# A change to a kernel

A Trainium2 kernel in raw Bass. Each change is traced through the code before it is run; then its result is given, and at the end why.

## The inputs

From the reference program:

~~~python
kernel_name = 'mk_gnn_resnorm_d2_gnn_r64_6af5fe'
~~~

The reference program's inputs, by name, type and shape:

~~~text
x: float32 [512, 128]
src: int32 [16896]
dst: int32 [16896]
edge_type_3: int32 [16896]
edge_weight: float32 [16896]
L0_gnn_conv1_wih: float32 [512, 128]
L0_gnn_conv1_whh: float32 [512, 128]
L0_gnn_conv1_bih: float32 [512]
L0_gnn_conv1_bhh: float32 [512]
L0_gnn_conv1_wl: float32 [128, 128]
L0_gnn_conv1_bl: float32 [128]
L0_gnn_conv1_wr: float32 [128, 128]
L0_gnn_conv2_wih: float32 [512, 128]
L0_gnn_conv2_whh: float32 [512, 128]
L0_gnn_conv2_bih: float32 [512]
L0_gnn_conv2_bhh: float32 [512]
L0_gnn_conv2_wl: float32 [128, 128]
L0_gnn_conv2_bl: float32 [128]
L0_gnn_conv2_wr: float32 [128, 128]
L1_gnn_weight: float32 [3, 128, 128]
~~~

## The kernel

This version passes the check below.

~~~python
from contextlib import ExitStack
import numpy as np
import concourse.bass as bass
from concourse import mybir
F32 = mybir.dt.float32
F16 = mybir.dt.float16
I32 = mybir.dt.int32
ACT = mybir.ActivationFunctionType
ALU = mybir.AluOpType
P = 128
H_SCALE = 2.0 ** 8
W_SCALE = 2.0 ** 7
G_SCALE = H_SCALE * W_SCALE
EPS = 1e-5
WARM = 6
GATE_I, GATE_F, GATE_G, GATE_O = range(4)
BANKS = ((GATE_I, GATE_F), (GATE_G, GATE_O))
def build_program(nc, x, src, dst, rel, edge_w, wih, whh, bih, bhh, wl, bl, wr, rgcn_w, out):
    N, C = x.shape
    E = src.shape[0]
    T = E // N
    NR = rgcn_w.shape[0]
    K = N // P
    G = 4 * C
    HN = N // 2
    UN = 3
    IT = T // UN
    SLOTS = UN * K
    TILES = E // P
    ET = TILES // SLOTS
    assert C == P and T % UN == 0 and TILES % SLOTS == 0 and N == 512
    gate_table = [nc.dram_tensor(f"gate_table{l}", (N, 2 * G), F16, kind="Internal").ap() for l in range(2)]
    msg_table = nc.dram_tensor("msg_table", (N, NR * C), F32, kind="Internal").ap()
    msg_rows = msg_table.rearrange("n (r c) -> (n r) c", c=C)
    with ExitStack() as ctx:
        def sb(name, shape, dt):
            return ctx.enter_context(nc.sbuf_tensor(name, shape, dt))
        def sem(name):
            return ctx.enter_context(nc.semaphore(name))
        def pair(name):
            return [sem(f"{name}_{h}") for h in range(2)]
        gates = ctx.enter_context(nc.psum_tensor("gates", [P, 2, 2, 2 * HN], F32))
        work = ctx.enter_context(nc.psum_tensor("work", [P, 4, 512], F32))
        gate_bank = [gates[:, b // 2, b % 2, :] for b in range(4)]
        table_bank = [gate_bank, [work[:, b, :] for b in (0, 1, 3, 2)]]
        x_nodes = sb("x_nodes", [P, K, C], F32)
        wih_rows = [sb(f"wih_rows{l}", [P, 4, C], F32) for l in range(2)]
        whh_rows = [sb(f"whh_rows{l}", [P, 4, C], F32) for l in range(2)]
        lin_rows = sb("lin_rows", [P, 4, C], F32)
        bias_in = sb("bias_in", [1, 2, 2, G], F32)
        bias_sum = sb("bias_sum", [1, 2, G], F32)
        bias_hi = sb("bias_hi", [1, 2, G], F16)
        bias_lo = sb("bias_lo", [1, 2, G], F16)
        bl1_col = sb("bl1_col", [P, 1], F32)
        bl2_row = sb("bl2_row", [1, C], F32)
        rgcn_sb = sb("rgcn_sb", [P, NR, C], F32)
        src_by_node = sb("src_by_node", [P, K, T], I32)
        src_steps = sb("src_steps", [P, T, K], I32)
        src_edges = sb("src_edges", [P, TILES], I32)
        dst_edges = sb("dst_edges", [P, TILES], I32)
        rel_edges = sb("rel_edges", [P, TILES], I32)
        norm_edges = sb("norm_edges", [P, TILES], F32)
        dst_f = sb("dst_f", [P, TILES], F32)
        msg_index = sb("msg_index", [P, TILES], I32)
        index_now = sb("index_now", [P, SLOTS], I32)
        ident = sb("ident", [P, P], F32)
        ident_scaled = sb("ident_scaled", [P, P], F16)
        ones_row = sb("ones_row", [1, P], F32)
        ones16 = sb("ones16", [1, P], F16)
        zeros16 = sb("zeros16", [P, 512], F16)
        node_iota_i = sb("node_iota_i", [P, N], I32)
        node_iota = sb("node_iota", [P, N], F16)
        xT = sb("xT", [P, N], F32)
        wihT = [sb(f"wihT{l}", [P, G], F32) for l in range(2)]
        whh_hi = [sb(f"whh_hi{l}", [P, G], F16) for l in range(2)]
        whh_lo = [sb(f"whh_lo{l}", [P, G], F16) for l in range(2)]
        linT = sb("linT", [P, 4, C], F32)
        table_sb = sb("table_sb", [P, K, 2, G], F16)
        rows = sb("rows", [P, SLOTS, 2, G], F16)
        act_g = sb("act_g", [P, 2, HN], F32)
        act_if = sb("act_if", [P, 2, 2 * HN], F32)
        act_o = sb("act_o", [P, 2, HN], F32)
        tanh_c = sb("tanh_c", [P, 2, HN], F32)
        prod_ig = sb("prod_ig", [P, 2, HN], F32)
        prod_fc = sb("prod_fc", [P, 2, HN], F32)
        cell = sb("cell", [P, 2, HN], F32)
        h_full = sb("h_full", [P, 2, HN], F32)
        h_hi = sb("h_hi", [P, 2, HN], F16)
        h_lo = sb("h_lo", [P, 2, HN], F16)
        h1T = sb("h1T", [P, N], F32)
        y = sb("y", [P, K, C], F32)
        stats = sb("stats", [P, K, 6], F32)
        mean_var = sb("mean_var", [P, K, 2], F32)
        var_eps = sb("var_eps", [P, K], F32)
        std = sb("std", [P, K], F32)
        rstd = sb("rstd", [P, K], F32)
        x2 = sb("x2", [P, K, C], F32)
        x2T = sb("x2T", [P, N], F32)
        table2_sb = sb("table2_sb", [P, K, NR * C], F32)
        edge_rows = sb("edge_rows", [P, SLOTS, C], F32)
        msg_hi = sb("msg_hi", [P, SLOTS, C], F16)
        msg_lo = sb("msg_lo", [P, SLOTS, C], F16)
        dst_onehot = sb("dst_onehot", [P, SLOTS, N], F16)
        aggT = sb("aggT", [P, N], F32)
        result = sb("result", [P, K, C], F32)
        x_loaded = sem("x_loaded")
        wih_loaded = [sem(f"wih_loaded{l}") for l in range(2)]
        whh_loaded = [sem(f"whh_loaded{l}") for l in range(2)]
        bias_loaded = [sem(f"bias_loaded{l}") for l in range(2)]
        src_loaded = sem("src_loaded")
        lin_loaded = sem("lin_loaded")
        bl_loaded = sem("bl_loaded")
        rgcn_loaded = sem("rgcn_loaded")
        edges_loaded = sem("edges_loaded")
        ident_ready = sem("ident_ready")
        ident16_ready = sem("ident16_ready")
        iota_ready = sem("iota_ready")
        index_ready = sem("index_ready")
        edge_ready = sem("edge_ready")
        bias_ready = sem("bias_ready")
        turned = sem("turned")
        turned_act = sem("turned_act")
        turned_dve = sem("turned_dve")
        whh_ready = sem("whh_ready")
        lin_ready = sem("lin_ready")
        warm_ready = sem("warm_ready")
        projected = sem("projected")
        table_hi = sem("table_hi")
        table_lo = sem("table_lo")
        table_stored = sem("table_stored")
        rows_in = [sem(f"rows_in{s}") for s in range(SLOTS)]
        rows_free = pair("rows_free")
        index_staged = sem("index_staged")
        held = sem("held")
        gates0 = pair("gates0")
        gates1 = pair("gates1")
        if_ready = pair("if_ready")
        g_ready = pair("g_ready")
        o_ready = pair("o_ready")
        ig_ready = pair("ig_ready")
        fc_ready = pair("fc_ready")
        c_ready = pair("c_ready")
        tanh_ready = pair("tanh_ready")
        h_hi_ready = pair("h_hi_ready")
        h_full_ready = pair("h_full_ready")
        h_lo_ready = pair("h_lo_ready")
        sage_done = sem("sage_done")
        h1T_ready = sem("h1T_ready")
        ln = sem("ln")
        ln_std = sem("ln_std")
        x2_ready = sem("x2_ready")
        x2_turned = sem("x2_turned")
        x2T_ready = sem("x2T_ready")
        msg_projected = sem("msg_projected")
        msg_taken = sem("msg_taken")
        msg_stored = sem("msg_stored")
        msg_free = sem("msg_free")
        msg_hi_ready = sem("msg_hi_ready")
        msg_lo_ready = sem("msg_lo_ready")
        onehot_ready = sem("onehot_ready")
        agg_done = sem("agg_done")
        aggT_ready = sem("aggT_ready")
        agg_turned = sem("agg_turned")
        result_ready = sem("result_ready")
        result_stored = sem("result_stored")
        block = ctx.enter_context(nc.Block())
        @block.sync
        def _(sp):
            sp.dma_start(x_nodes[:, :, :], x.rearrange("(k p) c -> p k c", p=P)).then_inc(x_loaded, 16)
            sp.dma_start(bias_in[:, 0, 0, :], bih[0].rearrange("(a g) -> a g", a=1)).then_inc(bias_loaded[0], 16)
            sp.dma_start(whh_rows[0][:, :, :], whh[0].rearrange("(g p) c -> p g c", p=P)).then_inc(whh_loaded[0], 16)
            sp.dma_start(src_by_node[:, :, :], src.rearrange("(k p t) -> p k t", p=P, k=K)).then_inc(src_loaded, 16)
            sp.dma_start(wih_rows[1][:, :, :], wih[1].rearrange("(g p) c -> p g c", p=P)).then_inc(wih_loaded[1], 16)
            sp.dma_start(whh_rows[1][:, :, :], whh[1].rearrange("(g p) c -> p g c", p=P)).then_inc(whh_loaded[1], 16)
            sp.dma_start(bias_in[:, 1, 0, :], bih[1].rearrange("(a g) -> a g", a=1)).then_inc(bias_loaded[1], 16)
            sp.dma_start(bias_in[:, 1, 1, :], bhh[1].rearrange("(a g) -> a g", a=1)).then_inc(bias_loaded[1], 16)
            for l in range(2):
                sp.dma_start(lin_rows[:, 2 * l, :], wl[l]).then_inc(lin_loaded, 16)
                sp.dma_start(lin_rows[:, 2 * l + 1, :], wr[l]).then_inc(lin_loaded, 16)
            sp.dma_start(bl1_col[:, :], bl[0].rearrange("(p a) -> p a", a=1)).then_inc(bl_loaded, 16)
            sp.dma_start(bl2_row[:, :], bl[1].rearrange("(a c) -> a c", a=1)).then_inc(bl_loaded, 16)
            for k in range(K):
                sp.wait_ge(table_lo, k + 1)
                sp.dma_start(gate_table[0][k * P:(k + 1) * P, :],
                             table_sb[:, k, :, :].rearrange("p a g -> p (a g)")).then_inc(table_stored, 16)
            sp.dma_start(rgcn_sb[:, :, :], rgcn_w.rearrange("r i o -> i r o")).then_inc(rgcn_loaded, 16)
            for buf, a in ((src_edges, src), (dst_edges, dst), (rel_edges, rel), (norm_edges, edge_w)):
                sp.dma_start(buf[:, :], a.rearrange("(p t) -> p t", p=P)).then_inc(edges_loaded, 16)
            for k in range(K):
                sp.wait_ge(table_lo, K + k + 1)
                sp.dma_start(gate_table[1][k * P:(k + 1) * P, :],
                             table_sb[:, k, :, :].rearrange("p a g -> p (a g)")).then_inc(table_stored, 16)
            for k in range(K):
                sp.wait_ge(msg_taken, k + 1)
                sp.dma_start(msg_table[k * P:(k + 1) * P, :], table2_sb[:, k, :]).then_inc(msg_stored, 16)
            for k in range(K):
                sp.wait_ge(result_ready, k + 1)
                sp.dma_start(out[k * P:(k + 1) * P, :], result[:, k, :]).then_inc(result_stored, 16)
            sp.wait_ge(result_stored, 16 * K)
        @block.gpsimd
        def _(pool):
            def hold(semaphore, value):
                pool.wait_ge(semaphore, value)
                pool.sem_inc(held, 1)
            def stage(j, indices, staged):
                pool.tensor_copy(index_now[:, j * K:(j + 1) * K], indices).then_inc(index_staged, 1)
                hold(index_staged, staged)
            pool.memset(ident[:, :], 0.0).then_inc(ident_ready, 1)
            pool.wait_ge(ident_ready, 1)
            pool.affine_select(out=ident[:, :], in_=ident[:, :], compare_op=ALU.not_equal, fill=1.0, base=0,
                               pattern=[[-1, P]], channel_multiplier=1).then_inc(ident_ready, 1)
            pool.iota(node_iota_i[:, :], pattern=[[1, N]], base=0, channel_multiplier=0).then_inc(iota_ready, 1)
            for h in range(2):
                pool.sem_inc(rows_free[h], UN)
            pool.sem_inc(msg_lo_ready, SLOTS)
            pool.wait_ge(index_ready, 1)
            for l in range(2):
                pool.wait_ge(table_stored, 16 * K * (l + 1))
                with pool.Fori(0, IT) as i:
                    for j in range(UN):
                        for h in range(2):
                            hold(rows_free[h], i * UN + (l * T + j + 1))
                        stage(j, src_steps[:, bass.ds(i * UN + j, 1), :].rearrange("p t k -> p (t k)"),
                              i * UN + (l * T + j + 1))
                        for s in range(j * K, (j + 1) * K):
                            pool.indirect_dma_start(
                                rows[:, s, :, :].rearrange("p a g -> p (a g)"), None, gate_table[l],
                                bass.IndirectOffsetOnAxis(index_now[:, s:s + 1], axis=0)).then_inc(rows_in[s], 16)
            pool.wait_ge(edge_ready, 2)
            pool.wait_ge(msg_stored, 16 * K)
            with pool.Fori(0, ET) as i:
                for j in range(UN):
                    hold(msg_lo_ready, i * SLOTS + (j + 1) * K)
                    stage(j, msg_index[:, bass.ds(i * SLOTS + j * K, K)], i * UN + (2 * T + j + 1))
                    for s in range(j * K, (j + 1) * K):
                        pool.indirect_dma_start(
                            edge_rows[:, s, :], None, msg_rows,
                            bass.IndirectOffsetOnAxis(index_now[:, s:s + 1], axis=0)).then_inc(rows_in[s], 16)
        @block.scalar
        def _(act):
            act.dma_start(wih_rows[0][:, :, :], wih[0].rearrange("(g p) c -> p g c", p=P)).then_inc(wih_loaded[0], 16)
            act.dma_start(bias_in[:, 0, 1, :], bhh[0].rearrange("(a g) -> a g", a=1)).then_inc(bias_loaded[0], 16)
            act.preload_act_table(ACT.Sigmoid)
            def take(group, dest):
                act.wait_ge(turned, group + 1)
                act.activation(dest, work[:, group % 4, :], ACT.Copy).then_inc(turned_act, 1)
            def table_parts(l):
                if l == 1:
                    act.wait_ge(table_stored, 16 * K)
                for k in range(K):
                    act.wait_ge(projected, l * K + k + 1)
                    act.activation(table_sb[:, k, 0, :], table_bank[l][k], ACT.Copy).then_inc(table_hi, 1)
            take(0, xT[:, :])
            table_parts(0)
            take(3, wihT[1][:, :])
            act.wait_ge(turned, 6)
            for a, scale in enumerate((1 / H_SCALE, 1.0) * 2):
                act.activation(linT[:, a, :], work[:, 1, a * C:(a + 1) * C], ACT.Copy,
                               scale=scale).then_inc(lin_ready, 1)
            for l in range(2):
                with act.Fori(0, IT) as i:
                    for j in range(UN):
                        def count(more=0):
                            return i * UN + (l * T + j + 1 + more)
                        for h in range(2):
                            act.wait_ge(gates0[h], count())
                            act.activation(act_if[:, h, :], gates[:, h, 0, :], ACT.Sigmoid,
                                           scale=1 / G_SCALE).then_inc(if_ready[h], 1)
                            act.wait_ge(gates1[h], count())
                            act.activation(act_g[:, h, :], gates[:, h, 1, 0:HN], ACT.Tanh,
                                           scale=1 / G_SCALE).then_inc(g_ready[h], 1)
                            other = 1 - h
                            act.wait_ge(h_full_ready[other], count(l) if other else count())
                            act.activation(h_hi[:, other, :], h_full[:, other, :], ACT.Copy
                                           ).then_inc(h_hi_ready[other], 1)
                            act.activation(act_o[:, h, :], gates[:, h, 1, HN:], ACT.Sigmoid,
                                           scale=1 / G_SCALE).then_inc(o_ready[h], 1)
                            act.wait_ge(c_ready[h], count())
                            act.activation(tanh_c[:, h, :], cell[:, h, :], ACT.Tanh).then_inc(tanh_ready[h], 1)
                if l == 0:
                    act.wait_ge(bl_loaded, 32)
                    act.wait_ge(sage_done, 1)
                    act.activation(h1T[:, :], work[:, 2, :], ACT.Relu, bias=bl1_col[:, :]).then_inc(h1T_ready, 1)
                    table_parts(1)
            act.preload_act_table(ACT.Sqrt)
            def norm_std(which):
                act.wait_ge(ln, which * (2 * K + 3) + 2 * K + 2)
                act.activation(std[:, :], var_eps[:, :], ACT.Sqrt).then_inc(ln_std, 1)
            norm_std(0)
            act.wait_ge(x2_turned, 1)
            act.activation(x2T[:, :], work[:, 0, :], ACT.Copy).then_inc(x2T_ready, 1)
            for k in range(0, K, 2):
                act.wait_ge(msg_projected, k + 1)
                if k >= 2:
                    act.wait_ge(msg_taken, k)
                act.activation(table2_sb[:, k, :], gate_bank[k][:, 0:NR * C], ACT.Copy).then_inc(msg_taken, 1)
            with act.Fori(0, ET) as i:
                for s in range(SLOTS):
                    act.wait_ge(rows_in[s], i * 16 + 16 * (2 * IT + 1))
                    act.wait_ge(msg_free, i * SLOTS + (s + 1))
                    act.activation(msg_hi[:, s, :], edge_rows[:, s, :], ACT.Copy,
                                   scale=norm_edges[:, bass.ds(i * SLOTS + s, 1)]).then_inc(msg_hi_ready, 1)
            act.wait_ge(agg_done, 1)
            act.activation(aggT[:, :], work[:, 1, :], ACT.Relu).then_inc(aggT_ready, 1)
            norm_std(1)
        @block.vector
        def _(dve):
            def take(group, dest):
                dve.wait_ge(turned, group + 1)
                dve.tensor_copy(dest, work[:, group % 4, :]).then_inc(turned_dve, 1)
            def split_whh(group, l):
                dve.wait_ge(turned, group + 1)
                dve.tensor_scalar(whh_hi[l][:, :], work[:, group % 4, :], W_SCALE, None,
                                  op0=ALU.mult).then_inc(whh_ready, 1)
                dve.wait_ge(whh_ready, 2 * l + 1)
                dve.scalar_tensor_tensor(whh_lo[l][:, :], work[:, group % 4, :], W_SCALE, whh_hi[l][:, :],
                                         op0=ALU.mult, op1=ALU.subtract).then_inc(whh_ready, 1)
            def table_parts(l):
                for k in range(K):
                    dve.wait_ge(table_hi, l * K + k + 1)
                    dve.tensor_tensor(table_sb[:, k, 1, :], table_bank[l][k], table_sb[:, k, 0, :],
                                      ALU.subtract).then_inc(table_lo, 1)
            def zero_state(l):
                dve.memset(cell[:, :, :], 0.0)
                dve.memset(h_full[:, 1, :], 0.0).then_inc(h_full_ready[1], 1)
                dve.memset(h_hi[:, 0, :], 0.0).then_inc(h_hi_ready[0], 1)
                dve.memset(h_lo[:, 0, :], 0.0).then_inc(h_lo_ready[0], 1)
            def bias_parts(l):
                dve.wait_ge(bias_loaded[l], 32)
                dve.tensor_tensor(bias_sum[:, l, :], bias_in[:, l, 0, :], bias_in[:, l, 1, :],
                                  ALU.add).then_inc(bias_ready, 1)
                dve.wait_ge(bias_ready, 3 * l + 1)
                dve.tensor_copy(bias_hi[:, l, :], bias_sum[:, l, :]).then_inc(bias_ready, 1)
                dve.wait_ge(bias_ready, 3 * l + 2)
                dve.tensor_tensor(bias_lo[:, l, :], bias_sum[:, l, :], bias_hi[:, l, :],
                                  ALU.subtract).then_inc(bias_ready, 1)
            dve.memset(zeros16[:, :], 0.0).then_inc(warm_ready, 1)
            dve.memset(ones16[:, :], 1.0)
            dve.memset(ones_row[:, :], 1.0)
            bias_parts(0)
            take(1, wihT[0][:, :])
            dve.wait_ge(ident_ready, 2)
            dve.tensor_scalar(ident_scaled[:, :], ident[:, :], G_SCALE, None, op0=ALU.mult).then_inc(ident16_ready, 1)
            dve.wait_ge(src_loaded, 16)
            dve.tensor_copy(src_steps[:, :, :].rearrange("p t k -> p k t"), src_by_node[:, :, :]).then_inc(index_ready, 1)
            zero_state(0)
            table_parts(0)
            split_whh(2, 0)
            split_whh(4, 1)
            bias_parts(1)
            dve.wait_ge(iota_ready, 1)
            dve.tensor_copy(node_iota[:, :], node_iota_i[:, :])
            dve.wait_ge(edges_loaded, 64)
            dve.tensor_copy(dst_f[:, :], dst_edges[:, :]).then_inc(edge_ready, 1)
            dve.scalar_tensor_tensor(msg_index[:, :], src_edges[:, :], float(NR), rel_edges[:, :],
                                     op0=ALU.mult, op1=ALU.add).then_inc(edge_ready, 1)
            for l in range(2):
                if l == 1:
                    zero_state(1)
                with dve.Fori(0, IT) as i:
                    for j in range(UN):
                        def count(more=0):
                            return i * UN + (l * T + j + 1 + more)
                        for h in range(2):
                            other = 1 - h
                            dve.wait_ge(if_ready[h], count())
                            dve.tensor_tensor(prod_fc[:, h, :], act_if[:, h, HN:], cell[:, h, :],
                                              ALU.mult).then_inc(fc_ready[h], 1)
                            dve.wait_ge(g_ready[h], count())
                            dve.tensor_tensor(prod_ig[:, h, :], act_if[:, h, 0:HN], act_g[:, h, :],
                                              ALU.mult).then_inc(ig_ready[h], 1)
                            dve.wait_ge(h_hi_ready[other], count() if other else count(l + 1))
                            dve.tensor_tensor(h_lo[:, other, :], h_full[:, other, :], h_hi[:, other, :],
                                              ALU.subtract).then_inc(h_lo_ready[other], 1)
                            dve.wait_ge(fc_ready[h], count())
                            dve.wait_ge(ig_ready[h], count())
                            dve.tensor_tensor(cell[:, h, :], prod_ig[:, h, :], prod_fc[:, h, :],
                                              ALU.add).then_inc(c_ready[h], 1)
                            dve.wait_ge(o_ready[h], count(1))
                            dve.wait_ge(tanh_ready[h], count())
                            dve.scalar_tensor_tensor(h_full[:, h, :], act_o[:, h, :], H_SCALE, tanh_c[:, h, :],
                                                     op0=ALU.mult, op1=ALU.mult).then_inc(h_full_ready[h], 1)
                if l == 0:
                    table_parts(1)
            steps = [0]
            def link(ins):
                steps[0] += 1
                ins.then_inc(ln, 1)
            def layer_norm(which, summand, residual, dest, ready):
                link(dve.tensor_tensor(y[:, :, :], summand, residual, ALU.add))
                dve.wait_ge(ln, steps[0])
                for k in range(K):
                    link(dve.bn_stats(stats[:, k, :], y[:, k, :]))
                for k in range(K):
                    dve.wait_ge(ln, steps[0] - K + 1)
                    link(dve.bn_aggr(mean_var[:, k, :], stats[:, k, :]))
                dve.wait_ge(ln, steps[0])
                link(dve.tensor_scalar(var_eps[:, :], mean_var[:, :, 1], EPS, None, op0=ALU.add))
                dve.wait_ge(ln_std, which + 1)
                link(dve.reciprocal(rstd[:, :], std[:, :]))
                dve.wait_ge(ln, steps[0])
                for k in range(K):
                    dve.tensor_scalar(dest[:, k, :], y[:, k, :], mean_var[:, k, 0:1], rstd[:, k:k + 1],
                                      op0=ALU.subtract, op1=ALU.mult).then_inc(ready, 1)
            dve.wait_ge(sage_done, 2)
            layer_norm(0, work[:, 3, :].rearrange("p (k c) -> p k c", k=K), x_nodes[:, :, :], x2, x2_ready)
            for k in range(1, K, 2):
                dve.wait_ge(msg_projected, k + 1)
                dve.wait_ge(msg_taken, k)
                dve.tensor_copy(table2_sb[:, k, :], gate_bank[k][:, 0:NR * C]).then_inc(msg_taken, 1)
            with dve.Fori(0, ET) as i:
                for s in range(SLOTS):
                    dve.wait_ge(msg_free, i * SLOTS + (s + 1))
                    dve.tensor_scalar(dst_onehot[:, s, :], node_iota[:, :], dst_f[:, bass.ds(i * SLOTS + s, 1)], None,
                                      op0=ALU.is_equal).then_inc(onehot_ready, 1)
                    dve.wait_ge(msg_hi_ready, i * SLOTS + (s + 1))
                    dve.scalar_tensor_tensor(msg_lo[:, s, :], edge_rows[:, s, :],
                                             norm_edges[:, bass.ds(i * SLOTS + s, 1)], msg_hi[:, s, :],
                                             op0=ALU.mult, op1=ALU.subtract
                                             ).then_inc(msg_lo_ready, 1)
            dve.wait_ge(agg_turned, 1)
            layer_norm(1, work[:, 2, :].rearrange("p (k c) -> p k c", k=K), x2[:, :, :], result, result_ready)
        @block.tensor
        def _(pe):
            def turn(group, blocks):
                for b, a in enumerate(blocks):
                    mm = pe.transpose(work[:, group % 4, b * P:(b + 1) * P], a, ident[:, :])
                mm.then_inc(turned, 1)
            def add_bias(l, k):
                pe.matmul(table_bank[l][k], ones16[:, :], bias_hi[:, l, :], start=True, stop=False,
                          skip_group_check=True)
                pe.matmul(table_bank[l][k], ones16[:, :], bias_lo[:, l, :], start=False, stop=False,
                          skip_group_check=True)
            def project(l, inT, k):
                pe.matmul(table_bank[l][k], inT[:, k * P:(k + 1) * P], wihT[l][:, :], start=False, stop=True,
                          skip_group_check=True).then_inc(projected, 1)
            def keep_warm(bank, n):
                for _ in range(n):
                    pe.matmul(bank, zeros16[:, 0:P], zeros16[:, :], start=True, stop=True)
            pe.wait_ge(warm_ready, 1)
            keep_warm(work[:, 3, :], WARM)
            pe.wait_ge(ident_ready, 2)
            pe.wait_ge(x_loaded, 16)
            turn(0, [x_nodes[:, k, :] for k in range(K)])
            pe.wait_ge(wih_loaded[0], 16)
            turn(1, [wih_rows[0][:, g, :] for g in range(4)])
            keep_warm(gate_bank[3], WARM)
            pe.wait_ge(bias_ready, 3)
            for k in range(K):
                add_bias(0, k)
            pe.wait_ge(turned_act, 1)
            pe.wait_ge(turned_dve, 1)
            for k in range(K):
                project(0, xT, k)
            pe.wait_ge(whh_loaded[0], 16)
            turn(2, [whh_rows[0][:, g, :] for g in range(4)])
            pe.wait_ge(wih_loaded[1], 16)
            turn(3, [wih_rows[1][:, g, :] for g in range(4)])
            pe.wait_ge(whh_loaded[1], 16)
            turn(4, [whh_rows[1][:, g, :] for g in range(4)])
            pe.wait_ge(lin_loaded, 64)
            turn(5, [lin_rows[:, g, :] for g in range(4)])
            pe.wait_ge(whh_ready, 4)
            pe.wait_ge(bias_ready, 6)
            pe.wait_ge(lin_ready, 4)
            for k in range(K - 1):
                add_bias(1, k)
            pe.matmul(work[:, 2, :], linT[:, 1, :], xT[:, :], start=True, stop=False, skip_group_check=True)
            for h in range(2):
                pe.sem_inc(o_ready[h], 1)
            pe.wait_ge(ident16_ready, 1)
            pe.wait_ge(table_lo, K)
            for l in range(2):
                with pe.Fori(0, IT) as i:
                    for j in range(UN):
                        def count(more=0):
                            return i * UN + (l * T + j + 1 + more)
                        for h in range(2):
                            for k in (2 * h, 2 * h + 1):
                                pe.wait_ge(rows_in[j * K + k], i * 16 + 16 * (l * IT + 1))
                            pe.wait_ge(o_ready[h], count())
                            for b in range(2):
                                for q, gate in enumerate(BANKS[b]):
                                    for k in range(2):
                                        for part in range(2):
                                            mm = pe.matmul(
                                                gates[:, h, b, q * HN + k * P:q * HN + (k + 1) * P],
                                                rows[:, j * K + 2 * h + k, part, gate * P:(gate + 1) * P],
                                                ident_scaled[:, :], start=(q == 0 and k == 0 and part == 0),
                                                stop=False, skip_group_check=True)
                            mm.then_inc(rows_free[h], 1)
                            def products(b, weights, state, last=False):
                                for q, gate in enumerate(BANKS[b]):
                                    for w in weights:
                                        mm = pe.matmul(gates[:, h, b, q * HN:(q + 1) * HN],
                                                       w[:, gate * P:(gate + 1) * P], state[:, h, :],
                                                       start=False, stop=last and q == 1, skip_group_check=True)
                                return mm
                            hi, lo = whh_hi[l], whh_lo[l]
                            pe.wait_ge(h_hi_ready[h], count() if h else count(l))
                            products(0, (hi, lo), h_hi)
                            pe.wait_ge(h_lo_ready[h], count() if h else count(l))
                            products(0, (hi,), h_lo, True).then_inc(gates0[h], 1)
                            products(1, (hi, lo), h_hi)
                            products(1, (hi,), h_lo, True).then_inc(gates1[h], 1)
                h_now = h_full[:, :, :].rearrange("p h n -> p (h n)")
                pe.wait_ge(o_ready[0], T * (l + 1) + 1)
                keep_warm(gate_bank[0], 2 * WARM)
                pe.wait_ge(h_full_ready[0], T * (l + 1))
                pe.wait_ge(h_full_ready[1], (T + 1) * (l + 1))
                if l == 0:
                    pe.matmul(work[:, 2, :], linT[:, 0, :], h_now, start=False, stop=True,
                              skip_group_check=True).then_inc(sage_done, 1)
                    keep_warm(gate_bank[0], WARM // 2)
                    pe.wait_ge(h1T_ready, 1)
                    for k in range(K - 1):
                        project(1, h1T, k)
                    add_bias(1, K - 1)
                    project(1, h1T, K - 1)
                    pe.wait_ge(bl_loaded, 32)
                    pe.wait_ge(table_lo, 2 * K)
                    for k in range(K):
                        o = work[:, 3, k * P:(k + 1) * P]
                        pe.matmul(o, h1T[:, k * P:(k + 1) * P], linT[:, 3, :], start=(k == 0), stop=False,
                                  skip_group_check=True)
                        pe.matmul(o, ones_row[:, :], bl2_row[:, :], start=False, stop=False,
                                  skip_group_check=True)
                else:
                    for k in range(K):
                        mm = pe.matmul(work[:, 3, k * P:(k + 1) * P], h_now[:, k * P:(k + 1) * P], linT[:, 2, :],
                                       start=False, stop=(k == K - 1), skip_group_check=True)
                    mm.then_inc(sage_done, 1)
                    keep_warm(gate_bank[0], 2 * WARM)
            for k in range(K):
                pe.wait_ge(x2_ready, k + 1)
                mm = pe.transpose(work[:, 0, k * P:(k + 1) * P], x2[:, k, :], ident[:, :])
            mm.then_inc(x2_turned, 1)
            pe.wait_ge(x2T_ready, 1)
            pe.wait_ge(rgcn_loaded, 16)
            for k in range(K):
                pe.matmul(gate_bank[k][:, 0:NR * C], x2T[:, k * P:(k + 1) * P],
                          rgcn_sb[:, :, :].rearrange("p r c -> p (r c)"), start=True, stop=True).then_inc(msg_projected, 1)
            pe.sem_inc(msg_free, SLOTS)
            pe.matmul(work[:, 1, :], zeros16[:, 0:P], zeros16[:, :], start=True, stop=False, skip_group_check=True)
            with pe.Fori(0, ET) as i:
                for s in range(SLOTS):
                    pe.wait_ge(msg_hi_ready, i * SLOTS + (s + 1))
                    pe.wait_ge(onehot_ready, i * SLOTS + (s + 1))
                    pe.matmul(work[:, 1, :], msg_hi[:, s, :], dst_onehot[:, s, :], start=False, stop=False,
                              skip_group_check=True)
                    pe.wait_ge(msg_lo_ready, i * SLOTS + (SLOTS + s + 1))
                    pe.matmul(work[:, 1, :], msg_lo[:, s, :], dst_onehot[:, s, :], start=False, stop=False,
                              skip_group_check=True).then_inc(msg_free, 1)
            pe.matmul(work[:, 1, :], zeros16[:, 0:P], zeros16[:, :], start=False, stop=True,
                      skip_group_check=True).then_inc(agg_done, 1)
            pe.wait_ge(aggT_ready, 1)
            for k in range(K):
                mm = pe.transpose(work[:, 2, k * P:(k + 1) * P], aggT[:, k * P:(k + 1) * P], ident[:, :])
            mm.then_inc(agg_turned, 1)
_LSTM = ["wih", "whh", "bih", "bhh", "wl", "bl", "wr"]
_INS = (["x", "src", "dst", "edge_type_3", "edge_weight"]
        + [f"L0_gnn_conv{l}_{w}" for l in (1, 2) for w in _LSTM] + ["L1_gnn_weight"])
def kernel(**inputs):
    import concourse.bacc as _bacc
    from concourse.bass_utils import run_bass_kernel_spmd as _run
    nc = _bacc.Bacc("TRN2", target_bir_lowering=False, num_devices=1)
    arrays, aps = {}, {}
    for name in _INS:
        a = np.ascontiguousarray(inputs[name])
        arrays[f"in_{name}"] = a
        aps[name] = nc.dram_tensor(f"in_{name}", a.shape, mybir.dt.from_np(a.dtype), kind="ExternalInput").ap()
    out = nc.dram_tensor("out", inputs["x"].shape, F32, kind="ExternalOutput").ap()
    both = {w: [aps[f"L0_gnn_conv{l}_{w}"] for l in (1, 2)] for w in _LSTM}
    build_program(nc, aps["x"], aps["src"], aps["dst"], aps["edge_type_3"], aps["edge_weight"],
                  both["wih"], both["whh"], both["bih"], both["bhh"], both["wl"], both["bl"], both["wr"],
                  aps["L1_gnn_weight"], out)
    r = _run(nc, [arrays], core_ids=[0])
    return r.results[0]["out"]
~~~

## The check

Each version is built for the chip and then run in the instruction-level simulator with its race detector on. The run must end, and the outputs must be finite and agree with the reference within bounds. A version can fail by a data race, a semaphore race, a deadlock, NaN or inf, wrong values, a read of memory that it has not written, or a refusal by the build. The simulator fills memory that was never written with NaN and refuses most reads of bytes that still belong to an earlier tile.

## Change 1, to the kernel above

~~~diff
--- before.py
+++ after.py
@@ -27,11 +27,25 @@
     IT = T // UN
     SLOTS = UN * K
     TILES = E // P
-    ET = TILES // SLOTS
-    assert C == P and T % UN == 0 and TILES % SLOTS == 0 and N == 512
+    ROUND = "GGPGGGPGGPG"
+    ROUNDS = 4
+    order, seen = [], {"G": 0, "P": 0}
+    for kind in ROUND * ROUNDS:
+        order.append((kind == "P", seen[kind]))
+        seen[kind] += 1
+    NM, NG, NPE = len(order), seen["G"], seen["P"]
+    ET = TILES // NM
+    PT = ET * NPE
+    GT = ET * NG
+    MS = NM // 2
+    GS = NG // 2
+    BATCH = NPE // 2
+    NB = NR * K
+    assert C == P and T % UN == 0 and TILES % NM == 0 and N == G and MS <= 2 * SLOTS
     gate_table = [nc.dram_tensor(f"gate_table{l}", (N, 2 * G), F16, kind="Internal").ap() for l in range(2)]
     msg_table = nc.dram_tensor("msg_table", (N, NR * C), F32, kind="Internal").ap()
     msg_rows = msg_table.rearrange("n (r c) -> (n r) c", c=C)
+    code_table = nc.dram_tensor("code_table", (PT, P), F16, kind="Internal").ap()
     with ExitStack() as ctx:
         def sb(name, shape, dt):
             return ctx.enter_context(nc.sbuf_tensor(name, shape, dt))
@@ -56,13 +70,19 @@
         rgcn_sb = sb("rgcn_sb", [P, NR, C], F32)
         src_by_node = sb("src_by_node", [P, K, T], I32)
         src_steps = sb("src_steps", [P, T, K], I32)
-        src_edges = sb("src_edges", [P, TILES], I32)
-        dst_edges = sb("dst_edges", [P, TILES], I32)
-        rel_edges = sb("rel_edges", [P, TILES], I32)
+        src_edges = sb("src_edges", [P, GT], I32)
+        rel_edges = sb("rel_edges", [P, GT], I32)
+        msg_index = sb("msg_index", [P, GT], I32)
+        src_tiles = sb("src_tiles", [PT, P], I32)
+        rel_tiles = sb("rel_tiles", [PT, P], I32)
+        code_tiles = sb("code_tiles", [PT, P], F16)
+        dst_tiles = sb("dst_tiles", [PT, P], I32)
+        dst_tiles_f = sb("dst_tiles_f", [PT, P], F32)
+        norm_tiles = sb("norm_tiles", [PT, P], F32)
+        dst_edges = sb("dst_edges", [P, GT], I32)
         norm_edges = sb("norm_edges", [P, TILES], F32)
         dst_f = sb("dst_f", [P, TILES], F32)
-        msg_index = sb("msg_index", [P, TILES], I32)
-        index_now = sb("index_now", [P, SLOTS], I32)
+        index_now = sb("index_now", [P, GS], I32)
         ident = sb("ident", [P, P], F32)
         ident_scaled = sb("ident_scaled", [P, P], F16)
         ones_row = sb("ones_row", [1, P], F32)
@@ -70,6 +90,8 @@
         zeros16 = sb("zeros16", [P, 512], F16)
         node_iota_i = sb("node_iota_i", [P, N], I32)
         node_iota = sb("node_iota", [P, N], F16)
+        block_iota_i = sb("block_iota_i", [P, NB], I32)
+        block_iota = sb("block_iota", [P, NB], F32)
         xT = sb("xT", [P, N], F32)
         wihT = [sb(f"wihT{l}", [P, G], F32) for l in range(2)]
         whh_hi = [sb(f"whh_hi{l}", [P, G], F16) for l in range(2)]
@@ -97,10 +119,14 @@
         x2 = sb("x2", [P, K, C], F32)
         x2T = sb("x2T", [P, N], F32)
         table2_sb = sb("table2_sb", [P, K, NR * C], F32)
-        edge_rows = sb("edge_rows", [P, SLOTS, C], F32)
-        msg_hi = sb("msg_hi", [P, SLOTS, C], F16)
-        msg_lo = sb("msg_lo", [P, SLOTS, C], F16)
-        dst_onehot = sb("dst_onehot", [P, SLOTS, N], F16)
+        table2_hi = sb("table2_hi", [P, K, NR * C], F16)
+        table2_lo = sb("table2_lo", [P, K, NR * C], F16)
+        edge_rows = sb("edge_rows", [P, GS, C], F32)
+        msg_hi = sb("msg_hi", [P, MS, C], F16)
+        msg_lo = sb("msg_lo", [P, MS, C], F16)
+        dst_onehot = [rows[:, s // 2, s % 2, :] for s in range(MS)]
+        code = sb("code", [P, (PT + BATCH) * P], F16)
+        code_onehot = sb("code_onehot", [P, 2, NB, BATCH * P], F16)
         aggT = sb("aggT", [P, N], F32)
         result = sb("result", [P, K, C], F32)
         x_loaded = sem("x_loaded")
@@ -112,6 +138,11 @@
         bl_loaded = sem("bl_loaded")
         rgcn_loaded = sem("rgcn_loaded")
         edges_loaded = sem("edges_loaded")
+        tiles_turned = sem("tiles_turned")
+        tiles_taken = sem("tiles_taken")
+        code_computed = sem("code_computed")
+        code_stored = sem("code_stored")
+        code_loaded = sem("code_loaded")
         ident_ready = sem("ident_ready")
         ident16_ready = sem("ident16_ready")
         iota_ready = sem("iota_ready")
@@ -154,6 +185,11 @@
         msg_projected = sem("msg_projected")
         msg_taken = sem("msg_taken")
         msg_stored = sem("msg_stored")
+        table2_hi_ready = sem("table2_hi_ready")
+        table2_lo_ready = sem("table2_lo_ready")
+        edge_rows_in = [sem(f"edge_rows_in{s}") for s in range(GS)]
+        code_onehot_ready = sem("code_onehot_ready")
+        pe_gathered = sem("pe_gathered")
         msg_free = sem("msg_free")
         msg_hi_ready = sem("msg_hi_ready")
         msg_lo_ready = sem("msg_lo_ready")
@@ -163,6 +199,12 @@
         agg_turned = sem("agg_turned")
         result_ready = sem("result_ready")
         result_stored = sem("result_stored")
+        def edge_column(i, m):
+            by_pe, n = order[m]
+            return bass.ds(i * NPE + n if by_pe else i * NG + (PT + n), 1)
+        def unscaled(m):
+            by_pe, n = order[m]
+            return gate_bank[n % 4][:, 0:C] if by_pe else edge_rows[:, n % GS, :]
         block = ctx.enter_context(nc.Block())
         @block.sync
         def _(sp):
@@ -184,8 +226,17 @@
                 sp.dma_start(gate_table[0][k * P:(k + 1) * P, :],
                              table_sb[:, k, :, :].rearrange("p a g -> p (a g)")).then_inc(table_stored, 16)
             sp.dma_start(rgcn_sb[:, :, :], rgcn_w.rearrange("r i o -> i r o")).then_inc(rgcn_loaded, 16)
-            for buf, a in ((src_edges, src), (dst_edges, dst), (rel_edges, rel), (norm_edges, edge_w)):
-                sp.dma_start(buf[:, :], a.rearrange("(p t) -> p t", p=P)).then_inc(edges_loaded, 16)
+            for buf, a in ((src_tiles, src), (rel_tiles, rel), (dst_tiles, dst), (norm_tiles, edge_w)):
+                sp.dma_start(buf[:, :], a[0:PT * P].rearrange("(t p) -> t p", p=P)).then_inc(edges_loaded, 16)
+            for buf, a in ((src_edges, src), (rel_edges, rel)):
+                sp.dma_start(buf[:, :], a[PT * P:].rearrange("(p t) -> p t", p=P)).then_inc(edges_loaded, 16)
+            for buf, a in ((dst_edges[:, :], dst), (norm_edges[:, PT:], edge_w)):
+                sp.dma_start(buf, a[PT * P:].rearrange("(p t) -> p t", p=P)).then_inc(edges_loaded, 16)
+            sp.wait_ge(code_computed, 1)
+            sp.dma_start(code_table, code_tiles[:, :]).then_inc(code_stored, 16)
+            sp.wait_ge(code_stored, 16)
+            sp.dma_start(code[:, 0:PT * P], code_table.rearrange("t p -> (t p)").partition_broadcast(P)
+                         ).then_inc(code_loaded, 16)
             for k in range(K):
                 sp.wait_ge(table_lo, K + k + 1)
                 sp.dma_start(gate_table[1][k * P:(k + 1) * P, :],
@@ -210,9 +261,10 @@
             pool.affine_select(out=ident[:, :], in_=ident[:, :], compare_op=ALU.not_equal, fill=1.0, base=0,
                                pattern=[[-1, P]], channel_multiplier=1).then_inc(ident_ready, 1)
             pool.iota(node_iota_i[:, :], pattern=[[1, N]], base=0, channel_multiplier=0).then_inc(iota_ready, 1)
+            pool.iota(block_iota_i[:, :], pattern=[[P, NB]], base=0, channel_multiplier=1).then_inc(iota_ready, 1)
             for h in range(2):
                 pool.sem_inc(rows_free[h], UN)
-            pool.sem_inc(msg_lo_ready, SLOTS)
+            pool.sem_inc(msg_lo_ready, NM)
             pool.wait_ge(index_ready, 1)
             for l in range(2):
                 pool.wait_ge(table_stored, 16 * K * (l + 1))
@@ -226,16 +278,21 @@
                             pool.indirect_dma_start(
                                 rows[:, s, :, :].rearrange("p a g -> p (a g)"), None, gate_table[l],
                                 bass.IndirectOffsetOnAxis(index_now[:, s:s + 1], axis=0)).then_inc(rows_in[s], 16)
-            pool.wait_ge(edge_ready, 2)
+            pool.wait_ge(edge_ready, 4)
             pool.wait_ge(msg_stored, 16 * K)
+            position = [m for m, (by_pe, _) in enumerate(order) if not by_pe]
             with pool.Fori(0, ET) as i:
-                for j in range(UN):
-                    hold(msg_lo_ready, i * SLOTS + (j + 1) * K)
-                    stage(j, msg_index[:, bass.ds(i * SLOTS + j * K, K)], i * UN + (2 * T + j + 1))
-                    for s in range(j * K, (j + 1) * K):
+                for j in range(NG // K):
+                    before = position[(j * K + K - 1 + NG - GS) % NG]
+                    hold(msg_lo_ready, i * NM + (before + 1 + (NM if j * K >= GS else 0)))
+                    s = j * K % GS
+                    pool.tensor_copy(index_now[:, s:s + K], msg_index[:, bass.ds(i * NG + j * K, K)]
+                                     ).then_inc(index_staged, 1)
+                    hold(index_staged, i * (NG // K) + (2 * T + j + 1))
+                    for s in range(s, s + K):
                         pool.indirect_dma_start(
                             edge_rows[:, s, :], None, msg_rows,
-                            bass.IndirectOffsetOnAxis(index_now[:, s:s + 1], axis=0)).then_inc(rows_in[s], 16)
+                            bass.IndirectOffsetOnAxis(index_now[:, s:s + 1], axis=0)).then_inc(edge_rows_in[s], 16)
         @block.scalar
         def _(act):
             act.dma_start(wih_rows[0][:, :, :], wih[0].rearrange("(g p) c -> p g c", p=P)).then_inc(wih_loaded[0], 16)
@@ -294,12 +351,18 @@
                 if k >= 2:
                     act.wait_ge(msg_taken, k)
                 act.activation(table2_sb[:, k, :], gate_bank[k][:, 0:NR * C], ACT.Copy).then_inc(msg_taken, 1)
+            for k in range(K):
+                act.wait_ge(msg_projected, k + 1)
+                act.activation(table2_hi[:, k, :], gate_bank[k][:, 0:NR * C], ACT.Copy).then_inc(table2_hi_ready, 1)
             with act.Fori(0, ET) as i:
-                for s in range(SLOTS):
-                    act.wait_ge(rows_in[s], i * 16 + 16 * (2 * IT + 1))
-                    act.wait_ge(msg_free, i * SLOTS + (s + 1))
-                    act.activation(msg_hi[:, s, :], edge_rows[:, s, :], ACT.Copy,
-                                   scale=norm_edges[:, bass.ds(i * SLOTS + s, 1)]).then_inc(msg_hi_ready, 1)
+                for m, (by_pe, n) in enumerate(order):
+                    if by_pe:
+                        act.wait_ge(pe_gathered, i * NPE + (n + 2))
+                    else:
+                        act.wait_ge(edge_rows_in[n % GS], i * (16 * (NG // GS)) + 16 * (n // GS + 1))
+                    act.wait_ge(msg_free, i * NM + (m + 1))
+                    act.activation(msg_hi[:, m % MS, :], unscaled(m), ACT.Copy,
+                                   scale=norm_edges[:, edge_column(i, m)]).then_inc(msg_hi_ready, 1)
             act.wait_ge(agg_done, 1)
             act.activation(aggT[:, :], work[:, 1, :], ACT.Relu).then_inc(aggT_ready, 1)
             norm_std(1)
@@ -348,15 +411,30 @@
             split_whh(2, 0)
             split_whh(4, 1)
             bias_parts(1)
-            dve.wait_ge(iota_ready, 1)
+            dve.wait_ge(iota_ready, 2)
             dve.tensor_copy(node_iota[:, :], node_iota_i[:, :])
-            dve.wait_ge(edges_loaded, 64)
-            dve.tensor_copy(dst_f[:, :], dst_edges[:, :]).then_inc(edge_ready, 1)
+            dve.tensor_copy(block_iota[:, :], block_iota_i[:, :]).then_inc(edge_ready, 1)
+            dve.memset(code[:, PT * P:], 0.0)
+            dve.wait_ge(edges_loaded, 128)
+            dve.scalar_tensor_tensor(code_tiles[:, :], rel_tiles[:, :], float(N), src_tiles[:, :],
+                                     op0=ALU.mult, op1=ALU.add).then_inc(code_computed, 1)
+            dve.tensor_copy(dst_f[:, PT:], dst_edges[:, :]).then_inc(edge_ready, 1)
+            dve.tensor_copy(dst_tiles_f[:, :], dst_tiles[:, :]).then_inc(edge_ready, 1)
             dve.scalar_tensor_tensor(msg_index[:, :], src_edges[:, :], float(NR), rel_edges[:, :],
                                      op0=ALU.mult, op1=ALU.add).then_inc(edge_ready, 1)
+            def build_code(first, batch, b):
+                dve.tensor_scalar(code_onehot[:, batch, b, :], code[:, first], block_iota[:, b:b + 1], None,
+                                  op0=ALU.is_equal).then_inc(code_onehot_ready, 1)
             for l in range(2):
                 if l == 1:
                     zero_state(1)
+                    dve.wait_ge(tiles_turned, 1)
+                    dve.tensor_copy(dst_f[:, 0:PT], gate_bank[0][:, 0:PT]).then_inc(tiles_taken, 1)
+                    dve.tensor_copy(norm_edges[:, 0:PT], gate_bank[0][:, PT:2 * PT]).then_inc(tiles_taken, 1)
+                    dve.wait_ge(edge_ready, 4)
+                    dve.wait_ge(code_loaded, 16)
+                    for b in range(NB):
+                        build_code(slice(0, BATCH * P), 0, b)
                 with dve.Fori(0, IT) as i:
                     for j in range(UN):
                         def count(more=0):
@@ -408,16 +486,24 @@
                 dve.wait_ge(msg_projected, k + 1)
                 dve.wait_ge(msg_taken, k)
                 dve.tensor_copy(table2_sb[:, k, :], gate_bank[k][:, 0:NR * C]).then_inc(msg_taken, 1)
+            for k in range(K):
+                dve.wait_ge(table2_hi_ready, k + 1)
+                dve.tensor_tensor(table2_lo[:, k, :], gate_bank[k][:, 0:NR * C], table2_hi[:, k, :],
+                                  ALU.subtract).then_inc(table2_lo_ready, 1)
             with dve.Fori(0, ET) as i:
-                for s in range(SLOTS):
-                    dve.wait_ge(msg_free, i * SLOTS + (s + 1))
-                    dve.tensor_scalar(dst_onehot[:, s, :], node_iota[:, :], dst_f[:, bass.ds(i * SLOTS + s, 1)], None,
+                for m in range(NM):
+                    dve.wait_ge(msg_free, i * NM + (m + 1))
+                    dve.tensor_scalar(dst_onehot[m % MS], node_iota[:, :], dst_f[:, edge_column(i, m)], None,
                                       op0=ALU.is_equal).then_inc(onehot_ready, 1)
-                    dve.wait_ge(msg_hi_ready, i * SLOTS + (s + 1))
-                    dve.scalar_tensor_tensor(msg_lo[:, s, :], edge_rows[:, s, :],
-                                             norm_edges[:, bass.ds(i * SLOTS + s, 1)], msg_hi[:, s, :],
-                                             op0=ALU.mult, op1=ALU.subtract
+                    dve.wait_ge(msg_hi_ready, i * NM + (m + 1))
+                    dve.scalar_tensor_tensor(msg_lo[:, m % MS, :], unscaled(m), norm_edges[:, edge_column(i, m)],
+                                             msg_hi[:, m % MS, :], op0=ALU.mult, op1=ALU.subtract
                                              ).then_inc(msg_lo_ready, 1)
+                    half, b = m // MS, m % MS
+                    if b == 0:
+                        dve.wait_ge(pe_gathered, i * NPE + (half * BATCH + 1))
+                    if b < NB:
+                        build_code(bass.ds(i * (NPE * P) + (half + 1) * BATCH * P, BATCH * P), 1 - half, b)
             dve.wait_ge(agg_turned, 1)
             layer_norm(1, work[:, 2, :].rearrange("p (k c) -> p k c", k=K), x2[:, :, :], result, result_ready)
         @block.tensor
@@ -517,6 +603,10 @@
                         project(1, h1T, k)
                     add_bias(1, K - 1)
                     project(1, h1T, K - 1)
+                    pe.wait_ge(edge_ready, 4)
+                    pe.transpose(gate_bank[0][:, 0:PT], dst_tiles_f[:, :], ident[0:PT, 0:PT])
+                    pe.transpose(gate_bank[0][:, PT:2 * PT], norm_tiles[:, :], ident[0:PT, 0:PT]
+                                 ).then_inc(tiles_turned, 1)
                     pe.wait_ge(bl_loaded, 32)
                     pe.wait_ge(table_lo, 2 * K)
                     for k in range(K):
@@ -525,6 +615,7 @@
                                   skip_group_check=True)
                         pe.matmul(o, ones_row[:, :], bl2_row[:, :], start=False, stop=False,
                                   skip_group_check=True)
+                    pe.wait_ge(tiles_taken, 2)
                 else:
                     for k in range(K):
                         mm = pe.matmul(work[:, 3, k * P:(k + 1) * P], h_now[:, k * P:(k + 1) * P], linT[:, 2, :],
@@ -540,16 +631,29 @@
             for k in range(K):
                 pe.matmul(gate_bank[k][:, 0:NR * C], x2T[:, k * P:(k + 1) * P],
                           rgcn_sb[:, :, :].rearrange("p r c -> p (r c)"), start=True, stop=True).then_inc(msg_projected, 1)
-            pe.sem_inc(msg_free, SLOTS)
+            pe.sem_inc(msg_free, MS)
+            pe.sem_inc(pe_gathered, 1)
             pe.matmul(work[:, 1, :], zeros16[:, 0:P], zeros16[:, :], start=True, stop=False, skip_group_check=True)
+            pe.wait_ge(table2_lo_ready, K)
             with pe.Fori(0, ET) as i:
-                for s in range(SLOTS):
-                    pe.wait_ge(msg_hi_ready, i * SLOTS + (s + 1))
-                    pe.wait_ge(onehot_ready, i * SLOTS + (s + 1))
-                    pe.matmul(work[:, 1, :], msg_hi[:, s, :], dst_onehot[:, s, :], start=False, stop=False,
+                for m in range(NM):
+                    by_pe, n = order[(m + 2) % NM]
+                    if by_pe:
+                        batch, e = divmod(n, BATCH)
+                        pe.wait_ge(code_onehot_ready, i * (2 * NB) + (batch + 1) * NB)
+                        for b in range(NB):
+                            r, k = divmod(b, K)
+                            for part, table in enumerate((table2_hi, table2_lo)):
+                                mm = pe.matmul(gate_bank[n % 4][:, 0:C], code_onehot[:, batch, b, e * P:(e + 1) * P],
+                                               table[:, k, r * C:(r + 1) * C], start=(b == 0 and part == 0),
+                                               stop=(b == NB - 1 and part == 1))
+                        mm.then_inc(pe_gathered, 1)
+                    pe.wait_ge(msg_hi_ready, i * NM + (m + 1))
+                    pe.wait_ge(onehot_ready, i * NM + (m + 1))
+                    pe.matmul(work[:, 1, :], msg_hi[:, m % MS, :], dst_onehot[m % MS], start=False, stop=False,
                               skip_group_check=True)
-                    pe.wait_ge(msg_lo_ready, i * SLOTS + (SLOTS + s + 1))
-                    pe.matmul(work[:, 1, :], msg_lo[:, s, :], dst_onehot[:, s, :], start=False, stop=False,
+                    pe.wait_ge(msg_lo_ready, i * NM + (NM + m + 1))
+                    pe.matmul(work[:, 1, :], msg_lo[:, m % MS, :], dst_onehot[m % MS], start=False, stop=False,
                               skip_group_check=True).then_inc(msg_free, 1)
             pe.matmul(work[:, 1, :], zeros16[:, 0:P], zeros16[:, :], start=False, stop=True,
                       skip_group_check=True).then_inc(agg_done, 1)
~~~

### Trace

1. The diff in order.
 - Constants: `ROUND` and `order` replace `ET = TILES // SLOTS`. `code_table` is a new DRAM tensor.
 - SBUF: edge columns split into gathered ones (`GT`) and PE ones (`PT` rows). New are `code`, `code_onehot`, `table2_hi/lo` and `block_iota`. `dst_onehot` becomes views of `rows`.
 - Semaphores: new ones for tiles, code, table parts, `edge_rows_in` and `pe_gathered`.
 - sync: eight edge loads, then a store and broadcast load of codes.
 - gpsimd: second iota, `msg_lo_ready` seeded with NM, gathers over GS slots.
 - scalar, vector, tensor: table split, tile turn in `gate_bank[0]`, one-hot gather in `gate_bank[n % 4]`, and the loop over `order`.

2. Constants. "GGPGGGPGGPG" has 8 G and 3 P, so NM=44, NG=32, NPE=12, MS=22, GS=16, BATCH=6. The asserts need T divisible by 3 and by 11. T is E // N = 33 (E=16896, TILES=132, ET=3, PT=36, GT=96). `edge_type_3` suggests NR=3, hence NB=12. MS=22 ≤ 24 holds.

3. Space, with those values, in bytes per partition. Inputs, biases and weights up to `rgcn_sb`: 30724. Index, tile and edge buffers: about 6530. Identities, ones, zeros, iotas: 5728. `xT` to `linT`: 12288. `table_sb` 8192, `rows` 24576, LSTM state 20480. `h1T` to `x2T`: about 8370. `table2_sb` 6144, its two halves 6144, `edge_rows` 8192, messages 11264, `code` 10752, `code_onehot` 2·12·768·2=36864, last two 4096. The total is about 200340, against roughly 208 KiB (212992) usable according to the Trainium skill's SBUF page. It fits by about 12 KB. Semaphores number near 115, below the 256 on the core, of which some are reserved.

4. Do the loads match the columns? PE tile t holds edges t·128+p as row t. The transposes put column t at partition p, in `dst_f[:, 0:PT]` and `norm_edges[:, 0:PT]`. Gathered columns use `a[PT * P:]` as (p t). `edge_column` gives i·12+n or 36+i·32+n; i=2, n=31 gives 131, the last column. Eight loads give 128, as awaited.

5. Codes. `rel*512+src` is at most 1535, exact in fp16. `block_iota[p,b]` is 128b+p, and b=r·4+k gives r·512+k·128+p, which is the node k·128+p under relation r. PE reads `table[:, k, r*C:...]` with `divmod(b, K)`. This matches.

6. The code path on sync: `code_computed` comes from DVE after `edges_loaded` 128, whose loads sync issued earlier. Store, wait 16, broadcast load: the DRAM read follows the landed store. DVE waits `code_loaded` 16. Before `code_computed`, DVE needs turns 2 and 4 from PE, whose inputs were loaded earlier. No cycle. The tail of `code` is memset on a disjoint range.

7. Tile turn. PE waits `edge_ready` 4 (block_iota, dst_f, dst_tiles_f, msg_index make 4), then transposes [36,128] with `ident[0:36,0:36]` into `gate_bank[0]`. Earlier readers of that bank finished before `keep_warm`, through `o_ready[0]`. The second transpose's start clears bits, not the data of columns 0–35. DVE copies both on `tiles_turned`, and PE stops at `tiles_taken` 2 before layer two writes the bank. DVE reaches that point after `table_parts(1)`, which needs, of PE, only work issued beforehand. ACT sees the new `norm_edges` through layer two's gates.

8. `rows` as one-hot storage: slots 0..21 map to `rows[:, 0..10, 0..1]`, each 512 fp16. PE waited for every gather into `rows` and read it before `sage_done` 2, on which DVE waits. No late DMA or matmul touches it.

9. Table split. ACT copies k=0 and k=2, DVE k=1 and k=3. Then ACT reads all four banks for `table2_hi`, waiting only on `msg_projected`. Can two engines meet in a bank? Bank 1: ACT's k=2 copy waited `msg_taken` 2, so DVE's k=1 is over. Bank 3: DVE's copy starts after ACT's k=2 copy, and ACT's hi[3] has no wait on it. That pair is read against read and unordered by semaphores. ACT first does hi[0], hi[1], hi[2], each about (172+384)/1.2≈460 ns, near 1.4 µs in all; DVE's copy takes about 0.5 µs. No overlap in time and no data hazard, though the PSUM page counts read pairs as collisions when simultaneous. This remains a small risk.
 DVE's lo[k] waits hi[k], and takes one PSUM input. PE waits `table2_lo_ready` 4 before its first gather, after all these reads.

10. `msg_free`: seeded 22; message g waits g+1, so message g−22 is consumed. NM=2·MS keeps slots aligned across trips. `msg_lo_ready` has 44 seeded; PE's m=0, i=0 waits 45, the first DVE increment.

11. Pool gathers. i=0, j=0: `position[19]`+1 ≤ 44, passes on the seed. j=4 (slot 0 again) waits `position[3]`+45: gather 3 has been read by ACT and DVE. i=1, j=0 waits 44+`position[19]`+1, gather 19 of trip 0 read. Staging counts i·8+2T+j+1 follow the 2T earlier increments. ACT waits i·32+16 or +32 per slot, each slot having its own semaphore.

12. PE gathers. At m the PE handles `order[(m+2)%44]`; m=42 and 43 wrap to G, G, so no P crosses trips. `pe_gathered` is seeded 1, gather n gives n+2, as ACT waits. Bank n%4 is rewritten by n+4, at least 13 positions later; the PE has then waited `msg_lo_ready` for position pos(n+4)−3, past pos(n). Wrap: n=8 to next n=0, same bank, also far apart. DVE reads the bank after `msg_hi_ready`, so ACT and DVE do not collide.

13. One-hot batches. DVE prebuilds batch 0 (12 increments). Half 0 builds batch 1 after i·12+1; half 1 builds the next batch 0 into slot 0 after i·12+7, meaning gathers 0–5 done. Gather 5 is at position 20, PE step 18, needing messages only through 17; DVE's wait follows message 22. PE's gather 6 at step 22 waits 24, finished by DVE at m=11. Trip 1 batch 0 waits 36, reached at m=33 of trip 0. The last trip's half 1 reads offset 4608..5375, the zeroed tail, in bounds. No cycle.

14. Values: exactly one one-hot entry selects hi plus lo, accumulated in fp32 with start at b=0 and stop at b=11. The scatter into `work[:, 1, :]` is another bank, so its bits survive.

15. Weighing: counts, slots and space close. The riskiest new access is the gather's reuse of `gate_bank[n % 4]`, closed by `pe.wait_ge(msg_lo_ready, i * NM + (NM + m + 1))`. The unordered read pair on bank 3 is the main doubt, separated by time. The forecast is that the version passes.

Verdict before the run: it passes the check (chance of passing: 77 in 100).

### Result

The version failed with a data race.

~~~text
PsumBankConflict: PSUM bank conflict (core 0): DVE READ(gates) and the earlier Activation READ(gates) both use PSUM bank 3, partitions 0-31, and nothing orders them: the earlier instruction is Activation instruction #685 and engine DVE is only synchronized with Activation instructions through #681.
Prior Instruction I-731 : ACT Activation wait:S[msg_projected]>=4 out=[dt.float16@table2_hi_set+1152:[[1536, 128], [1, 384]]] in=[dt.float32@gates_set+1536:[[2048, 128], [1, 384]], 0, 1, 0] func=ActivationFunctionType.Copy  update:S[table2_hi_ready]++1
Current Instruction I-1529 : DVE TensorCopy wait:S[msg_taken]>=3 out=[dt.float32@table2_sb_set+1152:[[1536, 128], [1, 384]]] in=[dt.float32@gates_set+1536:[[2048, 128], [1, 384]]]  update:S[msg_taken]++1
~~~

## Trying a fix

Step 9 found it: Activation #685, I-731, is `table2_hi` for k=3 behind `msg_projected` 4; I-1529 is DVE's k=3 copy behind `msg_taken` 3, the count reached by #681. ACT must await `msg_taken` 4; bounding the reads by time orders nothing.

~~~diff
--- before.py
+++ after.py
@@ -354,4 +354,5 @@
             for k in range(K):
                 act.wait_ge(msg_projected, k + 1)
+                act.wait_ge(msg_taken, k + 1)
                 act.activation(table2_hi[:, k, :], gate_bank[k][:, 0:NR * C], ACT.Copy).then_inc(table2_hi_ready, 1)
             with act.Fori(0, ET) as i:
~~~

`msg_taken` rises in a chain ACT, DVE, ACT, DVE, so the count k+1 includes the copy of bank k on either engine. DVE's copies need only projections and ACT's copies, all issued before this loop, so no cycle arises. No space or semaphore is added. The remaining risk is a fault in the gather loop that this stop hid; the bank reuse and wrapped counts there close when recounted, which leaves passing likely. Chance of passing: 86 in 100.

The patched version passed the check.

The run confirms that one wait on `msg_taken` is enough for the check; the patched version was not run on a chip. The patch cures the fault. For k=0 to 2 the added wait repeats counts that ACT has already reached or awaited, so only hi[3] is held anew, behind DVE's k=3 copy. The possible overlap of those two reads is given up, and no other part of the change.

## Why change 1 failed

The PSUM page of the Trainium skill gives the rule: two engines in one bank and quadrant must be ordered, reads against reads included. Before the change each bank of the message projection was copied once, by ACT for even k or by DVE for odd k, so no second reader had to be ordered.

On a chip, simultaneous reads raise `PSUM_COLLISION` and mostly return wrong data. Whether these two would overlap is not run: ACT's three earlier activations may separate them, but both can also be released by `msg_projected` 4.

The trace in hindsight. Step 9 noted "hi[3] has no wait on it" and then set the pair aside with "No overlap in time and no data hazard". Estimated durations were taken as an order. The estimate also assumed that ACT starts hi[0] and DVE its copy together with all projections done; a late fourth projection could release hi[3] and the copy together.

The two printed waits settle it without any run. Step 15 then called the pair the main doubt, named the gather's bank reuse as the riskiest access, and still forecast a pass. The other bank pairs of the table split hold, and the patched version passed with the gather loop untouched.

To carry over. When a change adds an access to a PSUM bank, find the semaphore waits, direct or through a chain, that order it against every access of another engine to the same bank and quadrant, reads included, and never let estimated instruction times stand in for those waits.
